# A change to a kernel

A Trainium2 kernel in raw Bass. Each change is traced through the code before it is run; then its result is given, and at the end why.

## The kernel

This version passes the check below. Parts that the changes do not touch are left out, as marked.

~~~python
from contextlib import ExitStack
import concourse.bass as bass
from concourse import mybir
F32 = mybir.dt.float32
F32R = mybir.dt.float32r
I32 = mybir.dt.int32
I16 = mybir.dt.int16
ALU = mybir.AluOpType
ACT = mybir.ActivationFunctionType
P = 128
CH = 512
NT = CH // P
BITS = 16
HID = 64
D = 256
KD = D // P
TWO_PI = 6.283185
TURNS = 30.0 / 6.283185307179586
ROUND = 12582912.0
QUANT = 256.0
SEG = 64
LN_EPS, RMS_EPS = 1e-5, 1e-6
RA = 3
RG = 3
RM = 2
EARLY = 3
LATE = ((), (3,), (), (4,), (5,), ())
ACT_GRID = ((), (3,), (4,), (5,), (6,), (7,), ())
ACT_OPERAND = ((), (0,), (1, 2), (3,), (4,), (5,), ())
def tower(nc, ids, ids_rows, w_sine, w_emb, impulse, vectors, w_gvd, w_gu, w_out, f_w1, f_w2, f_b2,
          out):
    NTOK = ids.shape[0]
    NCH = NTOK // CH
    NPAIR = NCH // 2
    FS = w_out.shape[0] // P
    FF = f_w2.shape[0] // P
    NG = 3 * KD
    assert NCH % 2 == 0 and NCH >= 6
    REST = EARLY + sum(len(v) for v in LATE)
    with ExitStack() as ctx:
        def sb(name, shape, dt=F32):
            return ctx.enter_context(nc.sbuf_tensor(name, shape, dt))
        def sem(name):
            return ctx.enter_context(nc.semaphore(name))
# ... lines 45 to 58 left out
        h3 = place["h3"].rearrange("p (b t d) -> p b t d", b=2, d=D)
# ... lines 60 to 73 left out
        bits_f = arena[0:2 * BITS, 0:2048].rearrange("p (j n) -> p j n", n=CH)
        sines = arena[:, 2048:4096].rearrange("p (j n) -> p j n", n=CH)
        turns = place["h3"].rearrange("p (j n) -> p j n", n=CH)
        whole = place["gvd"][:, 1536:2560].rearrange("p (b n) -> p b n", n=CH)
        wt = place["gvd"][:, 2560:2560 + 3 * P]
        wt1, wt2, wt3 = (wt[:, n * P:(n + 1) * P] for n in range(3))
        wt1 = wt1[0:2 * BITS]
# ... lines 81 to 85 left out
        ffn = sb("ffn", [P, FF, CH], F32R)
        def pair(name, blocks, width):
            return [sb(f"{name}_{s}", [P, blocks, width], F32R) for s in ("hi", "lo")]
        wgvd, wgu, wout = pair("wgvd", KD, 3 * D), pair("wgu", KD, 2 * FS * P), pair("wout", FS, D)
        wf1, wf2 = pair("wf1", KD, FF * P), pair("wf2", FF, D)
# ... lines 91 to 93 left out
        vecs = sb("vecs", [P, 3 + 5 * KD + FF])
# ... lines 95 to 100 left out
        act_s = sb("act_s", [P, NCH * NT])
        shift = sb("shift", [2 * BITS, 1], I32)
        ones_i = sb("ones_i", [2 * BITS, 1], I32)
        bitmask = sb("bitmask", [2 * BITS, 1], I32)
        expo = sb("expo", [P, 8])
        quarter = sb("quarter", [P, 1])
        st = sb("st", [P, NT, 6])
        mv = sb("mv", [P, NT, 2])
        st3 = sb("st3", [P, NT, 6])
        mv3 = sb("mv3", [P, NT, 2])
        nmean = sb("nmean", [P, NT])
        pin = sb("pin", [P, 2 * NT])
        scales = sb("scales", [P, 2 * NT])
# ... lines 114 to 119 left out
        bank = [ctx.enter_context(nc.psum_tensor(f"bank{n}", [P, CH], F32)) for n in range(8)]
        mmb = bank[0:4]
        trb = bank[4:6]
        rowb = bank[6:8]
        loads = {n: sem(f"load_{n}") for n in ("ids", "tok", "small", "gvd", "gu", "out", "w1", "w2")}
        s_const = sem("const_ready")
        s_mask = sem("mask_ready")
        s_bits = sem("bits_ready")
        s_bias = sem("sine_bias_ready")
        s_act = sem("act_scale_ready")
        s_vecs = sem("biases_scaled")
        s_tok_mm = sem("tok_mm")
        s_tok_t = sem("tok_turns")
        s_tok_k = sem("tok_whole")
        s_tok_r = sem("tok_reduced")
        s_tok_y = sem("tok_sine")
# ... lines 136 to 138 left out
        K = {}
        def stage(name, per_chunk):
            s = sem(name)
            K[name] = per_chunk
            return (s, per_chunk)
        emb_mm, t1_mm, gvd_mm, t2_mm, t3_mm = (stage(n, k) for n, k in (
            ("emb_mm", 2), ("t1_mm", KD), ("gvd_mm", NG), ("t2_mm", 2), ("t3_mm", KD)))
        gu_mm, out_mm, t4_mm, f1_mm, f2_mm = (stage(n, k) for n, k in (
            ("gu_mm", 2 * FS), ("out_mm", FS), ("t4_mm", KD), ("f1_mm", FF), ("f2_mm", 2)))
        x3_rdy, h_rdy, t1_hi, gvd_th, sq_rdy, t3_hi = (stage(n, k) for n, k in (
            ("x3_rdy", 1), ("h_rdy", 1), ("t1_hi", KD), ("gvd_th", NG), ("sq_rdy", 1),
            ("t3_hi", KD)))
# ... lines 151 to 158 left out
        h3_rdy, st3_rdy, mv3_rdy, xn3_rdy, t4_lo = (stage(n, k) for n, k in (
            ("h3_rdy", 2), ("st3_rdy", 1), ("mv3_rdy", 1), ("xn3_rdy", 1), ("t4_lo", KD)))
        seg_rdy, prod_rdy, interp_rdy, gelu_rdy, q_rdy, y_rdy = (stage(n, k) for n, k in (
            ("seg_rdy", FF), ("prod_rdy", FF), ("interp_rdy", FF), ("gelu_rdy", FF),
            ("q_rdy", 2), ("y_rdy", 2)))
        carry_rdy = stage("carry_rdy", 1)
        sw_lo_rdy = stage("sw_lo_rdy", FS)
        ln1_step, ln1_rdy, x_rdy, dec_rdy, r2_step, r2_rdy, hx_rdy = (stage(n, k) for n, k in (
            ("ln1_step", 1), ("ln1_rdy", 1), ("x_rdy", 1), ("dec_rdy", KD), ("r2_step", 1),
            ("r2_rdy", 1), ("hx_rdy", 1)))
        ln3_step, ln3_rdy, diff_rdy, ffn_rdy = (stage(n, k) for n, k in (
            ("ln3_step", 1), ("ln3_rdy", 1), ("diff_rdy", FF), ("ffn_rdy", FF)))
        stored = stage("stored", 16)
        def wait(eng, what, c, n, behind=0):
            s, per = what
            value = (c - behind) * per + n
            if isinstance(c, int):
                if value > 0:
                    eng.wait_ge(s, value)
            else:
                eng.wait_ge(s, value)
        def apart(eng):
            eng.nop(nofuse=True)
        GU0, GVD0, FF20, FF10 = 0, 2 * FS, 2 * FS + NG, 2 * FS + NG + 2
        USES = FF10 + FF
        assert USES % len(mmb) == 0
        def bank_free(eng, i, first, use):
            use, back = use - len(mmb), 0
            if use < 0:
                use, back = use + USES, 1
            j = i if isinstance(i, int) else first
            while True:
                if j - back < 0:
                    return
                if use < GVD0:
                    offset = 1
                elif use < FF20:
                    offset = 0
                elif use < FF10:
                    offset = 2
                else:
                    offset = 1
                if 0 <= j - back - offset < NCH:
                    break
                use -= len(mmb)
                if use < 0:
                    use, back = use + USES, back + 1
            c = i - back - offset
            if use < GVD0:
                wait(eng, sw_rdy if use % 2 else sg_rdy, c, use // 2 + 1)
            elif use < FF20:
                wait(eng, gvd_th, c, use - GVD0 + 1)
            elif use < FF10:
                wait(eng, y_rdy, c, use - FF20 + 1)
            else:
                wait(eng, pos_rdy, c, use - FF10 + 1)
        def iterations(eng, body):
            body(0, 0, 0)
            body(1, 1, 0)
            with eng.Fori(0, NPAIR - 1) as r:
                body(2 * r + 2, 2, r + 1)
                body(2 * r + 3, 3, r + 1)
            body(NCH, NCH, NPAIR)
            body(NCH + 1, NCH + 1, NPAIR)
        def active(first, looped_offset):
            return 0 <= first - looped_offset < NCH
        block = ctx.enter_context(nc.Block())
        @block.sync
        def _(sp):
            by_pair = ids.rearrange("(j g n) -> g j n", g=2, n=CH)
            for g in range(2):
                dst = bits_i[g * BITS:(g + 1) * BITS, :].rearrange("p (j n) -> p j n", n=CH)
                sp.dma_start(dst, by_pair[g].partition_broadcast(BITS)).then_inc(loads["ids"], 16)
            sp.dma_start(wt, w_sine).then_inc(loads["tok"], 16)
            sp.dma_start(vecs[:], vectors).then_inc(loads["tok"], 16)
            sp.dma_start(wemb[0:HID + 1, :], w_emb).then_inc(loads["small"], 16)
            sp.dma_start(ids_r, ids_rows).then_inc(loads["small"], 16)
            sp.dma_start(imp[:], impulse.partition_broadcast(P)).then_inc(loads["small"], 16)
            for name, dst, src in (("gvd", st_gvd, w_gvd), ("gu", st_gu, w_gu), ("out", st_out, w_out),
                                   ("w1", st_w1, f_w1), ("w2", st_w2, f_w2)):
                src = src.rearrange("(k p) n -> p k n", p=P)
                sp.dma_start(dst.rearrange("p (k n) -> p k n", k=src.shape[1]), src).then_inc(loads[name], 16)
            sp.dma_start(b2t[:], f_b2.partition_broadcast(P)).then_inc(stored[0], 16)
            o = out.rearrange("(c t p) d -> c p t d", t=NT, p=P)
            def body(i, first, pair_):
                if active(first, 2):
                    wait(sp, y_rdy, i - 2, 2)
                    sp.dma_start(o[i - 2], h3[:, first % 2]).then_inc(stored[0], 16)
            iterations(sp, body)
            sp.wait_ge(stored[0], 16 * (NCH + 1))
        NIDS, NTOKLOAD, NSMALL = 16 * 2, 16 * 2, 16 * 3
        @block.gpsimd
        def _(pool):
            nc.gpsimd.iota(shift[:], pattern=[[0, 1]], base=0, channel_multiplier=1).then_inc(s_const, 1)
            nc.gpsimd.memset(ones_i[:], 1).then_inc(s_const, 1)
            nc.gpsimd.memset(ident[:], 0.0).then_inc(s_const, 1)
            pool.wait_ge(s_const, 3)
            nc.gpsimd.affine_select(out=ident[:], in_=ident[:], compare_op=ALU.not_equal, fill=1.0, base=0,
                                    pattern=[[-1, P]], channel_multiplier=1).then_inc(s_const, 1)
            nc.gpsimd.memset(expo[:], -0.5).then_inc(s_const, 1)
            nc.gpsimd.memset(quarter[:], -0.25).then_inc(s_const, 1)
# ... lines 260 to 266 left out
            def difference(c, b):
                wait(pool, grid_rdy, c, b + 1)
                g = grid[:, b % RG]
                nc.gpsimd.tensor_tensor(g[:, 1], g[:, 1], g[:, 0], ALU.subtract).then_inc(diff_rdy[0], 1)
            def swiglu_lo(c, f):
                wait(pool, sw_hi_rdy, c, f + 1)
                nc.gpsimd.tensor_tensor(sw_lo[:, f % RA], th[:, f % 2], sw_hi[:, f % RA].bitcast(F32),
                                        ALU.subtract).then_inc(sw_lo_rdy[0], 1)
            def body(i, first, pair_):
                if active(first, 1):
                    swiglu_lo(i - 1, 0)
                if active(first, 2):
                    difference(i - 2, EARLY)
                if active(first, 0):
                    wait(pool, mv_rdy, i, 1)
                    apart(pool)
                    nc.gpsimd.tensor_scalar(nmean[:], mv[:, :, 0], -1.0, 0.0, ALU.mult, ALU.add)
                    nc.gpsimd.tensor_scalar(pin[:, 0:NT], mv[:, :, 1], 1.0, LN_EPS, ALU.mult, ALU.add)
                    nc.gpsimd.tensor_scalar(pin[:, NT:], mv[:, :, 1], 1.0 + RMS_EPS, RMS_EPS * LN_EPS, ALU.mult,
                                            ALU.add).then_inc(ln1_step[0], 1)
                    wait(pool, ln1_step, i, 1)
                    nc.gpsimd.tensor_tensor(scales[:], pin[:], expo[:, 0:2 * NT], ALU.pow).then_inc(ln1_rdy[0], 1)
                for f in range(1, FS):
                    if active(first, 1):
                        swiglu_lo(i - 1, f)
                    if active(first, 2) and EARLY + f < FF:
                        difference(i - 2, EARLY + f)
                    if f == FS - 1 and active(first, 0):
                        wait(pool, ln1_rdy, i, 1)
                        wait(pool, h_rdy, i, 1)
                        wait(pool, x2_rdy, i, 2, behind=1)
                        apart(pool)
                        for t in range(NT):
                            ins = nc.gpsimd.tensor_scalar(x[:, t], h[:, t], nmean[:, t:t + 1], scales[:, t:t + 1],
                                                          ALU.add, ALU.mult)
                        ins.then_inc(x_rdy[0], 1)
                if active(first, 0):
                    decay(i, 0)
                if active(first, 1):
                    wait(pool, mv3_rdy, i - 1, 1)
                    apart(pool)
                    nc.gpsimd.tensor_scalar(pin3[:], mv3[:, :, 1], 1.0, LN_EPS, ALU.mult, ALU.add).then_inc(ln3_step[0], 1)
                    wait(pool, ln3_step, i - 1, 1)
                    nc.gpsimd.tensor_tensor(rstd3[:], pin3[:], expo[:, 0:NT], ALU.pow).then_inc(ln3_rdy[0], 1)
                if active(first, 0):
                    decay(i, 1)
                if active(first, 1):
                    difference(i - 1, 0)
                if active(first, 0):
                    wait(pool, sq_rdy, i, 1)
                    apart(pool)
                    nc.gpsimd.tensor_scalar(pin2[:], ss[:], 1.0 / D, RMS_EPS, ALU.mult, ALU.add).then_inc(r2_step[0], 1)
                    wait(pool, r2_step, i, 1)
                    nc.gpsimd.tensor_tensor(r2[:], pin2[:], expo[:, 0:NT], ALU.pow).then_inc(r2_rdy[0], 1)
                if active(first, 1):
                    difference(i - 1, 1)
                if active(first, 0):
                    wait(pool, xn2_rdy, i, 1)
                    nc.gpsimd.tensor_tensor(place["x2"], place["x2"], place["h"], ALU.add).then_inc(hx_rdy[0], 1)
                if active(first, 1):
                    for b in range(2, EARLY):
                        difference(i - 1, b)
                if first == 0:
                    pool.wait_ge(s_whi, 5)
                    flat = lambda v: v[:].rearrange("p k n -> p (k n)")
                    nc.gpsimd.tensor_tensor(flat(wf2[1]), st_w2, flat(wf2[0]).bitcast(F32),
                                            ALU.subtract).then_inc(s_wlo_p, 1)
            iterations(pool, body)
        @block.tensor
        def _(pe):
            pe.wait_ge(loads["tok"], NTOKLOAD)
            for layer, w in enumerate((wt1, wt2, wt3)):
                for j in range(NPAIR):
                    if layer == 0:
                        pe.wait_ge(s_bits, j + 1)
                        src = bits_f[:, j]
                    else:
                        pe.wait_ge(s_tok_y, (layer - 1) * NPAIR + j + 1)
                        pe.wait_ge(s_tok_t, (layer - 1) * NPAIR + j + 1)
                        src = sines[:, j]
                    pe.matmul(mmb[j][:], w[:], src, start=True, stop=True).then_inc(s_tok_mm, 1)
            def embed(c):
                wait(pe, x3_rdy, c, 1)
                for t in range(NT):
                    mm = pe.matmul(rowb[t // 2][:, t % 2 * D:(t % 2 + 1) * D], x3[0:HID + 1, t * P:(t + 1) * P],
                                   wemb[0:HID + 1, :], start=True, stop=True)
                    if t % 2:
                        mm.then_inc(emb_mm[0], 1)
            def to_columns(src, done):
                for k in range(KD):
                    for t in range(NT):
                        mm = pe.transpose(trb[k][:, t * P:(t + 1) * P], src[:, t, k * P:(k + 1) * P], ident[:])
                    mm.then_inc(done[0], 1)
            def product(dst, w, cols, xs):
                terms = [(w[a][:, k, cols], xs[b][:, k]) for k in range(KD) for a, b in ((0, 0), (1, 0), (0, 1))]
                for n, (lhs, rhs) in enumerate(terms):
                    mm = pe.matmul(dst, lhs, rhs, start=n == 0, stop=n == len(terms) - 1)
                return mm
# ... lines 365 to 381 left out
            def down(i, first, t):
                use = FF20 + t // 2
                if t % 2 == 0:
                    bank_free(pe, i, first, use)
                for b in range(FF):
                    for e in range(2):
                        mm = pe.matmul(mmb[use % 4][:, t % 2 * D:(t % 2 + 1) * D], ffn[:, b, t * P:(t + 1) * P],
                                       wf2[e][:, b, :], start=b == 0 and e == 0, stop=b == FF - 1 and e == 1)
                if t % 2:
                    mm.then_inc(f2_mm[0], 1)
            def body(i, first, pair_):
                if active(first, 0):
                    if first == 0:
                        pe.wait_ge(loads["small"], NSMALL)
                        pe.wait_ge(s_const, 7)
                    wait(pe, h3_rdy, i - 1, 2, behind=1)
                    embed(i)
                if active(first, 1):
                    c = i - 1
                    wait(pe, t3_hi, c, KD)
                    wait(pe, t3_lo, c, KD)
# ... lines 403 to 422 left out
                if active(first, 0):
# ... lines 424 to 427 left out
                    wait(pe, t1_lo, i, KD)
                    for n in range(NG):
                        use = GVD0 + n
                        bank_free(pe, i, first, use)
                        col = (n % 3 * KD + n // 3) * P
                        product(mmb[use % 4][:], wgvd, slice(col, col + P), xta).then_inc(gvd_mm[0], 1)
                if active(first, 2):
                    wait(pe, ffn_rdy, i - 2, FF)
                    down(i, first, 0)
                    down(i, first, 1)
                if active(first, 1):
                    wait(pe, xn3_rdy, i - 1, 1)
                    to_columns(xn, t4_mm)
                if active(first, 2):
                    down(i, first, 2)
                if active(first, 1):
                    wait(pe, t4_hi, i - 1, KD)
                    wait(pe, t4_lo, i - 1, KD)
                    if first == 1:
                        pe.wait_ge(s_wlo_v, 2 * KD + 2)
                        pe.wait_ge(s_wlo_p, 1)
                if active(first, 0):
                    wait(pe, scan_rdy, i, KD)
                    for half in range(2):
                        for t in (2 * half, 2 * half + 1):
                            for k in range(KD):
                                mm = pe.transpose(trb[half][:, (t % 2 * KD + k) * P:(t % 2 * KD + k + 1) * P],
                                                  gate_t[:, k, t * P:(t + 1) * P], ident[:])
                        mm.then_inc(t2_mm[0], 1)
                for b in range(FF):
                    if active(first, 1):
                        use = FF10 + b
                        bank_free(pe, i, first, use)
                        product(mmb[use % 4][:], wf1, slice(b * P, (b + 1) * P), xtb).then_inc(f1_mm[0], 1)
                    if b == 1 and active(first, 2):
                        down(i, first, 3)
                    if b == FF - 2 and active(first, 0):
                        wait(pe, xn2_rdy, i, 1)
                        to_columns(xn, t3_mm)
            iterations(pe, body)
        @block.scalar
        def _(act):
            def scaled_hi(n, name, stg, w, k, scale):
                if k in (0, None):
                    act.wait_ge(loads[name], 16)
                if k is None:
                    ins = nc.scalar.activation(w[0][:].rearrange("p k n -> p (k n)"), stg, ACT.Copy, scale=scale)
                else:
                    ins = nc.scalar.activation(w[0][:, k], stg.rearrange("p (k n) -> p k n", k=KD)[:, k], ACT.Copy, scale=scale)
                if k in (KD - 1, None):
                    ins.then_inc(s_whi, 1)
            def take_sines(c, parity, pair_):
                wait(act, emb_mm, c, 2, behind=1)
                half = slice(parity * HID, (parity + 1) * HID)
                src = sines3[half, pair_] if isinstance(pair_, int) else sines3[half, bass.ds(pair_, 1), :].rearrange("p o n -> p (o n)")
                nc.scalar.activation(x3[0:HID, :], src, ACT.Copy).then_inc(x3_rdy[0], 1)
            def hi_parts(c, mm, dst, done):
                for k in range(KD):
                    wait(act, mm, c, k + 1)
                    nc.scalar.activation(dst[0][:, k], trb[k][:], ACT.Copy).then_inc(done[0], 1)
            def grid_values(c, b):
                wait(act, seg_rdy, c, b + 1)
                wait(act, gelu_rdy, c, b - RG + 1)
                g = grid[:, b % RG]
                nc.scalar.activation(g[:, 0], seg[:, b % RM], ACT.Gelu, scale=-1.0 / QUANT)
                nc.scalar.activation(g[:, 1], seg[:, b % RM], ACT.Gelu, scale=-1.0 / QUANT,
                                     bias=quarter[:]).then_inc(grid_rdy[0], 1)
            def to_operand(c, b):
                wait(act, gelu_rdy, c, b + 1)
                nc.scalar.activation(ffn[:, b], pos[:, b], ACT.Copy).then_inc(ffn_rdy[0], 1)
            def turns_of(n):
                layer, j = divmod(n, NPAIR)
                act.wait_ge(s_tok_mm, n + 1)
                nc.scalar.activation(turns[:, j], mmb[j][:], ACT.Identity, bias=bias_t[:, layer:layer + 1],
                                     scale=2 * TURNS if layer == 0 else TURNS).then_inc(s_tok_t, 1)
            def sine(n):
                layer, j = divmod(n, NPAIR)
                act.wait_ge(s_tok_r, n + 1)
                if layer == 1:
                    act.wait_ge(s_tok_mm, n + 1)
                dst = sines3[:, j] if layer == 2 else sines[:, j]
                nc.scalar.activation(dst, turns[:, j], ACT.Sin, scale=-TWO_PI).then_inc(s_tok_y, 1)
            act.wait_ge(s_bias, 1)
            for n in range(3 * NPAIR):
                turns_of(n)
                if n:
                    sine(n - 1)
                if n == 2 * NPAIR + 1:
                    act.wait_ge(s_tok_y, n)
                    take_sines(0, 0, 0)
            sine(3 * NPAIR - 1)
            act.wait_ge(s_vecs, 1)
            def body(i, first, pair_):
                parity = first % 2
                def take_embedding():
                    if first == 0:
                        act.wait_ge(s_act, 2)
                    wait(act, hx_rdy, i, 1, behind=1)
                    for t in range(NT):
                        if t % 2 == 0:
                            wait(act, emb_mm, i, t // 2 + 1)
                        if isinstance(i, int):
                            s = act_s[:, NT * i + t:NT * i + t + 1]
                        else:
                            s = act_s[:, bass.ds(NT * i + t, 1)]
                        ins = nc.scalar.activation(h[:, t], rowb[t // 2][:, t % 2 * D:(t % 2 + 1) * D], ACT.Copy, scale=s)
                    ins.then_inc(h_rdy[0], 1)
                if active(first, 1):
                    c = i - 1
                    if first == 1:
                        act.wait_ge(s_wlo_v, 2 * KD + 1)
                    for f in range(FS + 1):
                        if f < FS:
                            wait(act, gu_mm, c, 2 * f + 1)
                            wait(act, sw_lo_rdy, c, f - 1)
                            nc.scalar.activation(th[:, f % 2], mmb[(GU0 + 2 * f) % 4][:], ACT.Tanh,
                                                 scale=0.5).then_inc(th_rdy[0], 1)
                        if f == 0 and active(first, 0):
                            take_embedding()
                        if f >= 1:
                            wait(act, sw_rdy, c, f)
                            wait(act, out_mm, c, f - RA)
                            nc.scalar.activation(sw_hi[:, (f - 1) % RA], th[:, (f - 1) % 2], ACT.Copy).then_inc(sw_hi_rdy[0], 1)
                        if f == 2 and active(first, 0):
                            take_sines(i + 1, 1 - parity, pair_ if parity == 0 else (pair_ + 1) % NPAIR)
                        if active(first, 2):
                            for b in ACT_GRID[f]:
                                grid_values(i - 2, b)
                            for b in ACT_OPERAND[f]:
                                to_operand(i - 2, b)
                elif active(first, 2):
                    for b in range(EARLY, FF):
                        grid_values(i - 2, b)
                        to_operand(i - 2, b - EARLY)
                    for b in range(FF - EARLY, FF):
                        to_operand(i - 2, b)
                elif active(first, 0):
                    take_embedding()
                    for n, (name, stg, w) in enumerate((("gvd", st_gvd, wgvd), ("gu", st_gu, wgu))):
                        for k in range(KD):
                            scaled_hi(n, name, stg, w, k, norm_w[:, n, k:k + 1])
                    act.wait_ge(s_tok_y, 3 * NPAIR)
                    take_sines(i + 1, 1 - parity, pair_)
                if active(first, 0):
# ... lines 572 to 591 left out
                for b in range(FF):
                    if active(first, 1):
                        c = i - 1
                        src = mmb[(FF10 + b) % 4][:]
                        wait(act, f1_mm, c, b + 1)
                        nc.scalar.activation(mag[:, b], src, ACT.Abs, bias=f1_b[:, b:b + 1]).then_inc(mag_rdy[0], 1)
                        nc.scalar.activation(pos[:, b], src, ACT.Relu, bias=f1_b[:, b:b + 1]).then_inc(pos_rdy[0], 1)
                    if b == 0 and active(first, 0):
                        wait(act, x2_rdy, i, 2)
                        for t in range(NT):
                            ins = nc.scalar.activation(trb[t // 2][:, t % 2 * D:(t % 2 + 1) * D], x2[:, t], ACT.Square,
                                                       accum_out=ss[:, t:t + 1])
                        ins.then_inc(sq_rdy[0], 1)
                    if active(first, 1) and 1 <= b <= 3:
                        grid_values(i - 1, b - 1)
                    if b == 5 and active(first, 0):
                        hi_parts(i, t3_mm, xta, t3_hi)
            iterations(act, body)
        @block.vector
        def _(dve):
            V = nc.vector
            dve.wait_ge(s_const, 2)
            V.tensor_scalar(shift[:], shift[:], BITS - 1, None, ALU.bitwise_and).then_inc(s_mask, 1)
            dve.wait_ge(s_mask, 1)
            V.tensor_tensor(bitmask[:], ones_i[:], shift[:], ALU.logical_shift_left).then_inc(s_mask, 1)
            dve.wait_ge(loads["ids"], NIDS)
            dve.wait_ge(s_mask, 2)
            for j in range(NPAIR):
# ... lines 620 to 622 left out
                dve.wait_ge(s_mask, 3 + j)
                V.tensor_scalar(bits_f[:, j], bits_i[:, cols], 0.0, 0.5, ALU.is_gt, ALU.subtract).then_inc(s_bits, 1)
                if j == 0:
                    dve.wait_ge(loads["tok"], NTOKLOAD)
                    V.tensor_scalar(bias_t, bias_t, TURNS, None, ALU.mult).then_inc(s_bias, 1)
            for n in range(3 * NPAIR):
                j = n % NPAIR
                dve.wait_ge(s_tok_t, n + 1)
                V.tensor_scalar(whole[:, j % 2], turns[:, j], ROUND, None, ALU.add).then_inc(s_tok_k, 1)
                dve.wait_ge(s_tok_k, n + 1)
                V.scalar_tensor_tensor(out=turns[:, j], in0=whole[:, j % 2], scalar=ROUND, in1=turns[:, j],
                                       op0=ALU.subtract, op1=ALU.subtract).then_inc(s_tok_r, 1)
                if n == NPAIR:
                    dve.wait_ge(loads["small"], NSMALL)
                    V.tensor_scalar(ids_r[:], ids_r[:], (1 << BITS) - 1, None, ALU.bitwise_and).then_inc(s_act, 1)
                    dve.wait_ge(s_act, 1)
                    V.tensor_scalar(act_s[:], ids_r[:], 1.0, imp[:, 0:1], ALU.min, ALU.mult).then_inc(s_act, 1)
                    V.tensor_scalar(gvd_b[:, 0], gvd_b[:, 0], 0.5, None, ALU.mult)
                    V.tensor_scalar(gvd_b[:, 2], gvd_b[:, 2], 0.5, None, ALU.mult)
                    V.tensor_scalar(f1_b[:], f1_b[:], QUANT, None, ALU.mult).then_inc(s_vecs, 1)
            def split_lo(n, stg, w, k):
                if k == 0:
                    dve.wait_ge(s_whi, n + 1)
                v = stg.rearrange("p (k n) -> p k n", k=KD)
                V.scalar_tensor_tensor(out=w[1][:, k], in0=v[:, k], scalar=norm_w[:, n, k:k + 1],
                                       in1=w[0][:, k].bitcast(F32), op0=ALU.mult, op1=ALU.subtract).then_inc(s_wlo_v, 1)
# ... lines 649 to 653 left out
            def lo_parts(c, hi_done, dst, done):
                for k in range(KD):
                    wait(dve, hi_done, c, k + 1)
                    V.tensor_tensor(dst[1][:, k], trb[k][:], dst[0][:, k].bitcast(F32), ALU.subtract).then_inc(done[0], 1)
            def segments(c, b):
                wait(dve, mag_rdy, c, b + 1)
                wait(dve, grid_rdy, c, b - RM + 1)
                V.tensor_scalar(seg[:, b % RM], mag[:, b], 32768 - SEG, None, ALU.bitwise_and)
                V.tensor_scalar(mag[:, b], mag[:, b], SEG - 1, None, ALU.bitwise_and).then_inc(seg_rdy[0], 1)
            def interpolate(c, b):
                g = grid[:, b % RG]
                wait(dve, diff_rdy, c, b + 1)
                wait(dve, seg_rdy, c, b + 1)
                V.tensor_tensor(g[:, 1], g[:, 1], mag[:, b], ALU.mult).then_inc(prod_rdy[0], 1)
                wait(dve, prod_rdy, c, b + 1)
                V.scalar_tensor_tensor(out=g[:, 0], in0=g[:, 1], scalar=1.0 / SEG, in1=g[:, 0], op0=ALU.mult,
                                       op1=ALU.add).then_inc(interp_rdy[0], 1)
                if b + 2 < FF:
                    segments(c, b + 2)
                wait(dve, interp_rdy, c, b + 1)
                wait(dve, pos_rdy, c, b + 1)
                V.scalar_tensor_tensor(out=pos[:, b], in0=g[:, 0], scalar=QUANT, in1=pos[:, b], op0=ALU.mult,
                                       op1=ALU.add).then_inc(gelu_rdy[0], 1)
            def final(c, parity, half):
                b = mmb[(FF20 + half) % 4]
                wait(dve, f2_mm, c, half + 1)
                V.tensor_tensor(b[:].bitcast(I32).rearrange("p (t d) -> p t d", t=2), b[:].rearrange("p (t d) -> p t d", t=2),
                                b2t[:].rearrange("p (o d) -> p o d", o=1).broadcast_to([P, 2, D]), ALU.add).then_inc(q_rdy[0], 1)
                res = h3[:, parity, 2 * half:2 * half + 2].rearrange("p t d -> p (t d)")
                wait(dve, q_rdy, c, half + 1)
                V.scalar_tensor_tensor(out=res, in0=b[:].bitcast(I32), scalar=1.0 / QUANT, in1=res, op0=ALU.mult,
                                       op1=ALU.add).then_inc(y_rdy[0], 1)
            def stats(src, st_, mv_, c, s_stage, m_stage):
                for t in range(NT):
                    ins = V.bn_stats(st_[:, t], src(t))
                ins.then_inc(s_stage[0], 1)
                wait(dve, s_stage, c, 1)
                apart(dve)
                for t in range(NT):
                    ins = V.bn_aggr(mv_[:, t], st_[:, t])
                ins.then_inc(m_stage[0], 1)
            def body(i, first, pair_):
                parity = first % 2
                def first_stats():
                    wait(dve, x_rdy, i, 1, behind=1)
                    wait(dve, h_rdy, i, 1)
                    stats(lambda t: h[:, t], st, mv, i, st_rdy, mv_rdy)
                def first_norm():
                    wait(dve, ln1_rdy, i, 1)
                    wait(dve, h_rdy, i, 1)
                    wait(dve, t3_mm, i, KD, behind=1)
                    for t in range(NT):
                        ins = V.tensor_scalar(xn[:, t], h[:, t], mv[:, t, 0:1], scales[:, NT + t:NT + t + 1],
                                              ALU.subtract, ALU.mult)
                    ins.then_inc(xn_rdy[0], 1)
# ... lines 709 to 747 left out
                else:
                    if active(first, 0):
                        first_stats()
                        for k in range(KD):
                            split_lo(0, st_gvd, wgvd, k)
                        first_norm()
                        lo_parts(i, t1_hi, xta, t1_lo)
                        split_lo(1, st_gu, wgu, 0)
                    if active(first, 2):
                        for b in range(EARLY, FF):
                            interpolate(i - 2, b)
                if active(first, 0):
                    for k in range(KD):
                        wait(dve, gvd_th, i, 3 * k + 2)
                        V.scalar_tensor_tensor(out=val_t[:, k], in0=gate_t[:, k], scalar=1.0, in1=val_t[:, k], op0=ALU.add,
                                               op1=ALU.mult).then_inc(xs_rdy[0], 1)
                        if first == 0 and k == 0:
                            split_lo(1, st_gu, wgu, 1)
                for k in range(KD):
                    if active(first, 0):
                        wait(dve, dec_rdy, i, k + 1)
                        wait(dve, xs_rdy, i, k + 1)
                        start = carry[:, k:k + 1] if parity else 0.0
                        V.tensor_tensor_scan(gate_t[:, k], dec_t[:, k], val_t[:, k], start, ALU.mult, ALU.add).then_inc(scan_rdy[0], 1)
                    if k == 0 and active(first, 1):
                        third_norm(i - 1)
                if first == 1:
                    dve.wait_ge(stored[0], 16)
                    V.tensor_scalar(b2t[:], b2t[:], QUANT, None, ALU.mult).then_inc(s_mask, 1)
                    dve.wait_ge(s_mask, NPAIR + 3)
                if active(first, 2):
                    final(i - 2, parity, 0)
                if active(first, 0) and parity == 0:
                    wait(dve, scan_rdy, i, KD)
                    V.tensor_copy(carry[:], gate_t[:, :, CH - 1]).then_inc(carry_rdy[0], 1)
                if active(first, 1):
                    lo_parts(i - 1, t4_hi, xtb, t4_lo)
                if active(first, 0):
                    for half in range(2):
                        v = slice(2 * half, 2 * half + 2)
                        flat = lambda a: a[:, v].rearrange("p t d -> p (t d)")
                        wait(dve, t2_mm, i, half + 1)
                        wait(dve, x_rdy, i, 1)
                        V.scalar_tensor_tensor(out=flat(x2), in0=trb[half][:], scalar=0.5, in1=flat(x), op0=ALU.mult,
                                               op1=ALU.add).then_inc(x2_rdy[0], 1)
                if first == 0:
                    whole_lo(2, st_out, wout, 0.5)
                if active(first, 1):
                    segments(i - 1, 0)
                if active(first, 2):
                    final(i - 2, parity, 1)
                if active(first, 1):
                    segments(i - 1, 1)
                    interpolate(i - 1, 0)
                if active(first, 0):
                    wait(dve, r2_rdy, i, 1)
                    if active(first, 1):
                        wait(dve, t4_mm, i - 1, KD)
                    for t in range(NT):
                        ins = V.tensor_scalar(xn[:, t], x2[:, t], r2[:, t:t + 1], None, ALU.mult)
                    ins.then_inc(xn2_rdy[0], 1)
                for b in range(1, EARLY):
                    if active(first, 1):
                        interpolate(i - 1, b)
                    if b == 1 and active(first, 0):
                        lo_parts(i, t3_hi, xta, t3_lo)
                if first == 0:
                    whole_lo(3, st_w1, wf1, QUANT)
            iterations(dve, body)
def kernel(**inputs):
# ... lines 818 to 829 left out
    sine = _np.zeros((P, 3 * P), a[t + "w1"].dtype)
# ... lines 831 to 846 left out
    for name, v in laid:
        v = _np.ascontiguousarray(v)
        arrays[name] = v
        args.append(nc.dram_tensor(name, v.shape, _mybir.dt.from_np(v.dtype), kind="ExternalInput").ap())
    width = a[t + "wo"].shape[0]
    o = nc.dram_tensor("out", (batch * length, width), _mybir.dt.float32, kind="ExternalOutput").ap()
# ... lines 853 to 856 left out
~~~

## The check

Each version is built for the chip and then run in the instruction-level simulator with its race detector on. The run must end, and the outputs must be finite and agree with the reference within bounds. A version can fail by a data race, a semaphore race, a deadlock, NaN or inf, wrong values, a read of memory that it has not written, or a refusal by the build. The simulator fills memory that was never written with NaN and refuses most reads of bytes that still belong to an earlier tile.

## Change 1, to the kernel above

~~~diff
--- before.py
+++ after.py
@@ -104,6 +104,7 @@
         bitmask = sb("bitmask", [2 * BITS, 1], I32)
         expo = sb("expo", [P, 8])
         quarter = sb("quarter", [P, 1])
+        warm = sb("warm", [P, 1])
         st = sb("st", [P, NT, 6])
         mv = sb("mv", [P, NT, 2])
         st3 = sb("st3", [P, NT, 6])
@@ -220,8 +221,13 @@
                 body(2 * r + 3, 3, r + 1)
             body(NCH, NCH, NPAIR)
             body(NCH + 1, NCH + 1, NPAIR)
+        def early(first):
+            return FF if first == NCH else EARLY
         def active(first, looped_offset):
             return 0 <= first - looped_offset < NCH
+        SINE = sorted(((layer, j) for layer in range(3) for j in range(NPAIR)), key=lambda v: (2 * v[0] + v[1], v[1]))
+        AT = {v: n for n, v in enumerate(SINE)}
+        EMBED_0 = AT[2, 0] + 2
         block = ctx.enter_context(nc.Block())
         @block.sync
         def _(sp):
@@ -241,11 +247,16 @@
             sp.dma_start(b2t[:], f_b2.partition_broadcast(P)).then_inc(stored[0], 16)
             o = out.rearrange("(c t p) d -> c p t d", t=NT, p=P)
             def body(i, first, pair_):
-                if active(first, 2):
+                if first == NCH + 1:
+                    for half in range(2):
+                        v = slice(2 * half, 2 * half + 2)
+                        wait(sp, y_rdy, i - 2, half + 1)
+                        sp.dma_start(o[i - 2][:, v], h3[:, first % 2, v]).then_inc(stored[0], 16)
+                elif active(first, 2):
                     wait(sp, y_rdy, i - 2, 2)
                     sp.dma_start(o[i - 2], h3[:, first % 2]).then_inc(stored[0], 16)
             iterations(sp, body)
-            sp.wait_ge(stored[0], 16 * (NCH + 1))
+            sp.wait_ge(stored[0], 16 * (NCH + 2))
         NIDS, NTOKLOAD, NSMALL = 16 * 2, 16 * 2, 16 * 3
         @block.gpsimd
         def _(pool):
@@ -275,7 +286,7 @@
             def body(i, first, pair_):
                 if active(first, 1):
                     swiglu_lo(i - 1, 0)
-                if active(first, 2):
+                if active(first, 1) and active(first, 2):
                     difference(i - 2, EARLY)
                 if active(first, 0):
                     wait(pool, mv_rdy, i, 1)
@@ -289,7 +300,7 @@
                 for f in range(1, FS):
                     if active(first, 1):
                         swiglu_lo(i - 1, f)
-                    if active(first, 2) and EARLY + f < FF:
+                    if active(first, 1) and active(first, 2) and EARLY + f < FF:
                         difference(i - 2, EARLY + f)
                     if f == FS - 1 and active(first, 0):
                         wait(pool, ln1_rdy, i, 1)
@@ -324,7 +335,7 @@
                     wait(pool, xn2_rdy, i, 1)
                     nc.gpsimd.tensor_tensor(place["x2"], place["x2"], place["h"], ALU.add).then_inc(hx_rdy[0], 1)
                 if active(first, 1):
-                    for b in range(2, EARLY):
+                    for b in range(2, early(first)):
                         difference(i - 1, b)
                 if first == 0:
                     pool.wait_ge(s_whi, 5)
@@ -334,17 +345,6 @@
             iterations(pool, body)
         @block.tensor
         def _(pe):
-            pe.wait_ge(loads["tok"], NTOKLOAD)
-            for layer, w in enumerate((wt1, wt2, wt3)):
-                for j in range(NPAIR):
-                    if layer == 0:
-                        pe.wait_ge(s_bits, j + 1)
-                        src = bits_f[:, j]
-                    else:
-                        pe.wait_ge(s_tok_y, (layer - 1) * NPAIR + j + 1)
-                        pe.wait_ge(s_tok_t, (layer - 1) * NPAIR + j + 1)
-                        src = sines[:, j]
-                    pe.matmul(mmb[j][:], w[:], src, start=True, stop=True).then_inc(s_tok_mm, 1)
             def embed(c):
                 wait(pe, x3_rdy, c, 1)
                 for t in range(NT):
@@ -352,6 +352,21 @@
                                    wemb[0:HID + 1, :], start=True, stop=True)
                     if t % 2:
                         mm.then_inc(emb_mm[0], 1)
+            pe.wait_ge(loads["tok"], NTOKLOAD)
+            for layer, j in SINE:
+                w = (wt1, wt2, wt3)[layer]
+                if layer == 0:
+                    pe.wait_ge(s_bits, j + 1)
+                    src = bits_f[:, j]
+                else:
+                    pe.wait_ge(s_tok_y, AT[layer - 1, j] + 1)
+                    pe.wait_ge(s_tok_t, AT[layer - 1, j] + 1)
+                    src = sines[:, j]
+                pe.matmul(mmb[j][:], w[:], src, start=True, stop=True).then_inc(s_tok_mm, 1)
+                if (layer, j) == SINE[EMBED_0]:
+                    pe.wait_ge(loads["small"], NSMALL)
+                    pe.wait_ge(s_const, 7)
+                    embed(0)
             def to_columns(src, done):
                 for k in range(KD):
                     for t in range(NT):
@@ -389,11 +404,20 @@
                                        wf2[e][:, b, :], start=b == 0 and e == 0, stop=b == FF - 1 and e == 1)
                 if t % 2:
                     mm.then_inc(f2_mm[0], 1)
+            def last_down(i):
+                wait(pe, h3_rdy, i - 2, 2)
+                for b in range(FF):
+                    wait(pe, ffn_rdy, i - 2, b + 1)
+                    for t in range(NT):
+                        dst = rowb[t // 2][:, t % 2 * D:(t % 2 + 1) * D]
+                        for e in range(2):
+                            mm = pe.matmul(dst, ffn[:, b, t * P:(t + 1) * P], wf2[e][:, b, :],
+                                           start=b == 0 and e == 0 and t % 2 == 0,
+                                           stop=b == FF - 1 and e == 1 and t % 2 == 1, skip_group_check=True)
+                        if b == FF - 1 and t % 2:
+                            mm.then_inc(f2_mm[0], 1)
             def body(i, first, pair_):
-                if active(first, 0):
-                    if first == 0:
-                        pe.wait_ge(loads["small"], NSMALL)
-                        pe.wait_ge(s_const, 7)
+                if active(first, 0) and first > 0:
                     wait(pe, h3_rdy, i - 1, 2, behind=1)
                     embed(i)
                 if active(first, 1):
@@ -431,14 +455,20 @@
                         bank_free(pe, i, first, use)
                         col = (n % 3 * KD + n // 3) * P
                         product(mmb[use % 4][:], wgvd, slice(col, col + P), xta).then_inc(gvd_mm[0], 1)
-                if active(first, 2):
+                if first == NCH + 1:
+                    last_down(i)
+                elif active(first, 2):
                     wait(pe, ffn_rdy, i - 2, FF)
                     down(i, first, 0)
                     down(i, first, 1)
+                    if first == NCH:
+                        down(i, first, 2)
                 if active(first, 1):
                     wait(pe, xn3_rdy, i - 1, 1)
                     to_columns(xn, t4_mm)
-                if active(first, 2):
+                if first == NCH:
+                    down(i, first, 3)
+                elif active(first, 2) and first < NCH:
                     down(i, first, 2)
                 if active(first, 1):
                     wait(pe, t4_hi, i - 1, KD)
@@ -459,7 +489,7 @@
                         use = FF10 + b
                         bank_free(pe, i, first, use)
                         product(mmb[use % 4][:], wf1, slice(b * P, (b + 1) * P), xtb).then_inc(f1_mm[0], 1)
-                    if b == 1 and active(first, 2):
+                    if b == 1 and active(first, 2) and first < NCH:
                         down(i, first, 3)
                     if b == FF - 2 and active(first, 0):
                         wait(pe, xn2_rdy, i, 1)
@@ -496,42 +526,44 @@
                 wait(act, gelu_rdy, c, b + 1)
                 nc.scalar.activation(ffn[:, b], pos[:, b], ACT.Copy).then_inc(ffn_rdy[0], 1)
             def turns_of(n):
-                layer, j = divmod(n, NPAIR)
+                layer, j = SINE[n]
                 act.wait_ge(s_tok_mm, n + 1)
                 nc.scalar.activation(turns[:, j], mmb[j][:], ACT.Identity, bias=bias_t[:, layer:layer + 1],
                                      scale=2 * TURNS if layer == 0 else TURNS).then_inc(s_tok_t, 1)
             def sine(n):
-                layer, j = divmod(n, NPAIR)
+                layer, j = SINE[n]
                 act.wait_ge(s_tok_r, n + 1)
                 if layer == 1:
                     act.wait_ge(s_tok_mm, n + 1)
                 dst = sines3[:, j] if layer == 2 else sines[:, j]
                 nc.scalar.activation(dst, turns[:, j], ACT.Sin, scale=-TWO_PI).then_inc(s_tok_y, 1)
-            act.wait_ge(s_bias, 1)
-            for n in range(3 * NPAIR):
-                turns_of(n)
+            def take_embedding(i, first):
+                if first == 0:
+                    act.wait_ge(s_act, 2)
+                wait(act, hx_rdy, i, 1, behind=1)
+                for t in range(NT):
+                    if t % 2 == 0:
+                        wait(act, emb_mm, i, t // 2 + 1)
+                    if isinstance(i, int):
+                        s = act_s[:, NT * i + t:NT * i + t + 1]
+                    else:
+                        s = act_s[:, bass.ds(NT * i + t, 1)]
+                    ins = nc.scalar.activation(h[:, t], rowb[t // 2][:, t % 2 * D:(t % 2 + 1) * D], ACT.Copy, scale=s)
+                ins.then_inc(h_rdy[0], 1)
+            last = 3 * NPAIR - 1
+            for n in range(last + 2):
+                if n <= last:
+                    turns_of(n)
                 if n:
                     sine(n - 1)
-                if n == 2 * NPAIR + 1:
+                if n - 1 == AT[2, 0]:
                     act.wait_ge(s_tok_y, n)
                     take_sines(0, 0, 0)
-            sine(3 * NPAIR - 1)
+                if n - 1 == EMBED_0:
+                    take_embedding(0, 0)
             act.wait_ge(s_vecs, 1)
             def body(i, first, pair_):
                 parity = first % 2
-                def take_embedding():
-                    if first == 0:
-                        act.wait_ge(s_act, 2)
-                    wait(act, hx_rdy, i, 1, behind=1)
-                    for t in range(NT):
-                        if t % 2 == 0:
-                            wait(act, emb_mm, i, t // 2 + 1)
-                        if isinstance(i, int):
-                            s = act_s[:, NT * i + t:NT * i + t + 1]
-                        else:
-                            s = act_s[:, bass.ds(NT * i + t, 1)]
-                        ins = nc.scalar.activation(h[:, t], rowb[t // 2][:, t % 2 * D:(t % 2 + 1) * D], ACT.Copy, scale=s)
-                    ins.then_inc(h_rdy[0], 1)
                 if active(first, 1):
                     c = i - 1
                     if first == 1:
@@ -543,7 +575,7 @@
                             nc.scalar.activation(th[:, f % 2], mmb[(GU0 + 2 * f) % 4][:], ACT.Tanh,
                                                  scale=0.5).then_inc(th_rdy[0], 1)
                         if f == 0 and active(first, 0):
-                            take_embedding()
+                            take_embedding(i, first)
                         if f >= 1:
                             wait(act, sw_rdy, c, f)
                             wait(act, out_mm, c, f - RA)
@@ -555,14 +587,7 @@
                                 grid_values(i - 2, b)
                             for b in ACT_OPERAND[f]:
                                 to_operand(i - 2, b)
-                elif active(first, 2):
-                    for b in range(EARLY, FF):
-                        grid_values(i - 2, b)
-                        to_operand(i - 2, b - EARLY)
-                    for b in range(FF - EARLY, FF):
-                        to_operand(i - 2, b)
                 elif active(first, 0):
-                    take_embedding()
                     for n, (name, stg, w) in enumerate((("gvd", st_gvd, wgvd), ("gu", st_gu, wgu))):
                         for k in range(KD):
                             scaled_hi(n, name, stg, w, k, norm_w[:, n, k:k + 1])
@@ -602,10 +627,17 @@
                             ins = nc.scalar.activation(trb[t // 2][:, t % 2 * D:(t % 2 + 1) * D], x2[:, t], ACT.Square,
                                                        accum_out=ss[:, t:t + 1])
                         ins.then_inc(sq_rdy[0], 1)
-                    if active(first, 1) and 1 <= b <= 3:
+                    if active(first, 1) and 1 <= b <= early(first):
                         grid_values(i - 1, b - 1)
+                    if first == NCH and b >= 4:
+                        to_operand(i - 1, b - 4)
                     if b == 5 and active(first, 0):
                         hi_parts(i, t3_mm, xta, t3_hi)
+                if first == NCH:
+                    to_operand(i - 1, FF - 4)
+                    grid_values(i - 1, FF - 1)
+                    for b in range(FF - 3, FF):
+                        to_operand(i - 1, b)
             iterations(act, body)
         @block.vector
         def _(dve):
@@ -626,11 +658,11 @@
                     dve.wait_ge(loads["tok"], NTOKLOAD)
                     V.tensor_scalar(bias_t, bias_t, TURNS, None, ALU.mult).then_inc(s_bias, 1)
             for n in range(3 * NPAIR):
-                j = n % NPAIR
+                j = SINE[n][1]
                 dve.wait_ge(s_tok_t, n + 1)
-                V.tensor_scalar(whole[:, j % 2], turns[:, j], ROUND, None, ALU.add).then_inc(s_tok_k, 1)
+                V.tensor_scalar(whole[:, n % 2], turns[:, j], ROUND, None, ALU.add).then_inc(s_tok_k, 1)
                 dve.wait_ge(s_tok_k, n + 1)
-                V.scalar_tensor_tensor(out=turns[:, j], in0=whole[:, j % 2], scalar=ROUND, in1=turns[:, j],
+                V.scalar_tensor_tensor(out=turns[:, j], in0=whole[:, n % 2], scalar=ROUND, in1=turns[:, j],
                                        op0=ALU.subtract, op1=ALU.subtract).then_inc(s_tok_r, 1)
                 if n == NPAIR:
                     dve.wait_ge(loads["small"], NSMALL)
@@ -674,8 +706,7 @@
                 wait(dve, pos_rdy, c, b + 1)
                 V.scalar_tensor_tensor(out=pos[:, b], in0=g[:, 0], scalar=QUANT, in1=pos[:, b], op0=ALU.mult,
                                        op1=ALU.add).then_inc(gelu_rdy[0], 1)
-            def final(c, parity, half):
-                b = mmb[(FF20 + half) % 4]
+            def final(c, parity, half, b):
                 wait(dve, f2_mm, c, half + 1)
                 V.tensor_tensor(b[:].bitcast(I32).rearrange("p (t d) -> p t d", t=2), b[:].rearrange("p (t d) -> p t d", t=2),
                                 b2t[:].rearrange("p (o d) -> p o d", o=1).broadcast_to([P, 2, D]), ALU.add).then_inc(q_rdy[0], 1)
@@ -694,6 +725,7 @@
                 ins.then_inc(m_stage[0], 1)
             def body(i, first, pair_):
                 parity = first % 2
+                down_bank = rowb if first == NCH + 1 else [mmb[(FF20 + half) % 4] for half in range(2)]
                 def first_stats():
                     wait(dve, x_rdy, i, 1, behind=1)
                     wait(dve, h_rdy, i, 1)
@@ -753,9 +785,6 @@
                         first_norm()
                         lo_parts(i, t1_hi, xta, t1_lo)
                         split_lo(1, st_gu, wgu, 0)
-                    if active(first, 2):
-                        for b in range(EARLY, FF):
-                            interpolate(i - 2, b)
                 if active(first, 0):
                     for k in range(KD):
                         wait(dve, gvd_th, i, 3 * k + 2)
@@ -776,7 +805,7 @@
                     V.tensor_scalar(b2t[:], b2t[:], QUANT, None, ALU.mult).then_inc(s_mask, 1)
                     dve.wait_ge(s_mask, NPAIR + 3)
                 if active(first, 2):
-                    final(i - 2, parity, 0)
+                    final(i - 2, parity, 0, down_bank[0])
                 if active(first, 0) and parity == 0:
                     wait(dve, scan_rdy, i, KD)
                     V.tensor_copy(carry[:], gate_t[:, :, CH - 1]).then_inc(carry_rdy[0], 1)
@@ -795,7 +824,7 @@
                 if active(first, 1):
                     segments(i - 1, 0)
                 if active(first, 2):
-                    final(i - 2, parity, 1)
+                    final(i - 2, parity, 1, down_bank[1])
                 if active(first, 1):
                     segments(i - 1, 1)
                     interpolate(i - 1, 0)
@@ -806,7 +835,7 @@
                     for t in range(NT):
                         ins = V.tensor_scalar(xn[:, t], x2[:, t], r2[:, t:t + 1], None, ALU.mult)
                     ins.then_inc(xn2_rdy[0], 1)
-                for b in range(1, EARLY):
+                for b in range(1, early(first)):
                     if active(first, 1):
                         interpolate(i - 1, b)
                     if b == 1 and active(first, 0):
~~~

### Trace

1. Hunks in order.
- `warm = sb("warm", [P, 1])`: a new SBUF tensor of 4 bytes per partition.
- `early`: FF in trip NCH, else EARLY; `SINE`, `AT`, `EMBED_0`: a new order for the sine-tower steps, plus an index.
- sync: the last chunk is stored as two DMAs; the final count becomes `16 * (NCH + 2)`.
- gpsimd: `difference` for the last chunk moves into trip NCH.
- tensor: the sine loop is reordered, `embed(0)` goes inside it, `last_down` writes `rowb`, and `down` moves in trip NCH.
- scalar: `turns_of`/`sine` index `SINE`; `take_embedding` is hoisted and run for chunk 0 inside the sine loop; the prologue loop is rewritten; the last chunk's grid and operand work moves to trip NCH.
- vector: `whole` is indexed by n, `final` takes a bank, `interpolate` for the last chunk moves.

2. Sizes. `ACT_GRID` reaches 7 and has 7 entries, which fits FF=8, FS=6. With 4096 ids, NCH=8 and NPAIR=4. Then GVD0=12, FF20=18, FF10=20, USES=28, a multiple of 4.

3. Sine order. SINE = (0,0),(0,1),(1,0),(0,2),(1,1),(0,3),(2,0),(1,2),(2,1),(1,3),(2,2),(2,3). AT[2,0]=6 and EMBED_0=8. Does it deadlock? Matmul 2 needs `s_tok_y` 1, given by `sine(0)` in ACT trip 1, which needs only matmul 1. Matmul 8 needs count 5, from `sine(4)` in trip 5. `embed(0)` follows matmul 8 and needs `x3_rdy` 1, from `take_sines(0, 0, 0)` in trip 7, which needs matmuls up to 7. Trip 9 first needs matmul 9, behind `embed(0)`; both can proceed. Matmul 11 needs count 10, from `sine(9)` in trip 10. No cycle.

4. Reuse inside the tower. `mmb[j]` is rewritten after `s_tok_t` reaches AT[layer-1,j]+1. `sines[:, j]` is rewritten for layer 1 after `s_tok_mm` n+1. `whole[:, n % 2]` is rewritten at n+2 only after `turns_of(n+2)`, which ACT issues after `sine(n)` waited `s_tok_r` n+1. These hold.

5. Waits of the removed ACT prologue. The removed lines are `act.wait_ge(s_bias, 1)`, the loop `for n in range(3 * NPAIR)`, the wait on `s_tok_y` n before `take_sines`, and the final `sine`. The new prologue has `last = 3 * NPAIR - 1`, the loop, the `s_tok_y` wait, and afterwards `act.wait_ge(s_vecs, 1)`. The wait on `s_bias` does not come back anywhere in the printed scalar code. What did it order?

6. Writer: DVE at j == 0 issues `bits_f[:, 0]` with `s_bits` +1, then waits `loads["tok"]`, then `V.tensor_scalar(bias_t, bias_t, TURNS, None, ALU.mult).then_inc(s_bias, 1)`. Reader: `turns_of(0)` passes `bias=bias_t[:, layer:layer + 1]`, layer 0, waiting only for `s_tok_mm` 1. Matmul 0 waits `loads["tok"]` and `s_bits` 1.

7. Is there another path from the bias write to `turns_of(0)`? `s_bits` 1 is incremented by the instruction before the scaling, so it cannot cover it. `loads["tok"]` says the raw bias has landed, not that it is scaled. No ACT instruction in this prologue waits for `s_mask`, and its counts ahead of `s_bits` 1 are raised before the scaling. `s_act` and `s_vecs` are waited later. Matmul 0 depends on neither. So the DVE write of `bias_t` and the ACT read in `turns_of(0)` have no ordering edge. The Trainium skill's architecture page says engines run in parallel and synchronise only through semaphores; elapsed time of the matmul is no order. For n=1, `s_bits` 2 follows the scaling on the DVE queue, but trip 0 is already exposed. If the read came first, the bias for chunk pair 0, layer 0 would be missing a factor TURNS.

8. Early embedding. `take_embedding(0, 0)` waits `s_act` 2 and `emb_mm`, then writes `h` before `turns_of(10)`. Where `h` lies in relation to the tower's scratch is in unprinted lines, so nothing is concluded. DVE reaches `first_stats` only after its own loop waited `s_tok_t` 12, so the first gvd matmuls still follow every `turns_of` read of `mmb`.

9. Trip NCH. PE issues down 0, 1, 2, the t4 transposes, down 3, then f1. `bank_free` for down 2 goes 19→15→11 and waits `sw_rdy` of chunk 7. f1 b=3 waits `y_rdy` of chunk 6, half 2, which DVE can give after `segments(7, 0)`. ACT `grid_values(7, 3)` at b=4 needs seg 4, behind mag 4 and grid 2, and gelu 1, behind mag 3 and grid 1. `to_operand(7, 0)` overwrites `ffn[:, 0]` after `f1_mm` 5, behind down 3 on PE, whose matmuls complete in order. Each of grid, difference, interpolate and operand counts 8 for chunk 7. No cycle shows.

10. `last_down`. It waits `h3_rdy` 16 before writing `rowb`, then `ffn_rdy` 56+b+1. Only t even carries `start`, at b=0, e=0. By the Trainium skill's PSUM page that clears the whole bank's bits, so t odd's first matmul overwrites and later ones add. `f2_mm` for half 0 comes after t=1's last matmul; bank 7 stays separate from the bank DVE then reads. The arithmetic is right.

11. Stores: 1 for `b2t`, 7 whole chunks, 2 halves: 10 = NCH+2. `h3[:, 1, v]` and `o[7][:, v]` are both [P, 2, D]. `warm` is never accessed.

12. Weighing. The later moves trace cleanly as far as the lines are printed. The fault met first, at the first ACT instruction and on every schedule, is the unordered pair on `bias_t`: `s_bias` is incremented and nobody waits for it. Wrong values are only a possible consequence if the read wins; the missing order is certain. The forecast is a data race reported on `bias_t` between DVE's scaling and ACT's `turns_of(0)`.

Verdict before the run: it fails with a data race (chance of passing: 4 in 100).

### Result

The version failed with a data race.

~~~text
RaceCondition: Single-core race (core 0)
READ(vecs) without proper synchronization with prior op WRITE(vecs) which is DVE instruction #5, but this READ is only synchronized with DVE instructions through #4.
Prior Instruction I-3052 : DVE TensorScalarPtr wait:S[load_tok]>=32 out=[dt.float32@vecs_set:[[21, 128], [1, 3]]] in=[dt.float32@vecs_set:[[21, 128], [1, 3]], 4.7746482927568605] op0=AluOpType.mult reverse0=False op1=AluOpType.bypass reverse1=False apply_transpose=False is_tensor_scalar_addr=False is_scalar_tensor_tensor=False is_tensor_tensor_scan=False negate_second_output=False  update:S[sine_bias_ready]++1
Current Instruction I-2150 : ACT Activation wait:S[tok_mm]>=1 out=[dt.float32@arena_set+4608:[[18432, 128], [1, 512]]] in=[dt.float32@bank0_set:[[512, 128], [1, 512]], dt.float32@vecs_set:[[21, 128], [1, 1]], 9.549296585513721, 0] func=ActivationFunctionType.Identity  update:S[tok_turns]++1
~~~

## Trying a fix

Step 7 found it. In the message, the WRITE of `vecs` by DVE instruction #5 is the `TURNS` scaling, which increments `sine_bias_ready`; the ACT READ is `turns_of(0)`, which waits only for `tok_mm` 1. ACT is synchronized with DVE through #4, one short.

~~~diff
--- before.py
+++ after.py
@@ -551,4 +551,5 @@
                     ins = nc.scalar.activation(h[:, t], rowb[t // 2][:, t % 2 * D:(t % 2 + 1) * D], ACT.Copy, scale=s)
                 ins.then_inc(h_rdy[0], 1)
+            act.wait_ge(s_bias, 1)
             last = 3 * NPAIR - 1
             for n in range(last + 2):
~~~

The wait puts the scaling of all three columns of `bias_t` before every `turns_of` on ACT. DVE gives `s_bias` 1 without needing ACT, so no cycle arises and no count changes. What remains is what the race may have hidden: the early write of `h`, whose place in the arena is not printed, and the accumulation in `last_down`. Both look likely sound, so a pass is expected. Chance of passing: 88 in 100.

The patched version passed the check.

The run confirms that the one restored wait closes the race, and that the early write of `h` and the accumulation in `last_down` pass the check; the patched version was not run on a chip. The patch cures the fault. It gives up no part of the change, only the chance for `turns_of(0)` to start before the scaling. No other printed place needs the same repair.

## Why change 1 failed

The deciding rule comes from the code and the message, and the Trainium skill's architecture page agrees: engines run in parallel, synchronise only through semaphores, and unsynchronised access to the same memory is a real hazard. Before the change, `act.wait_ge(s_bias, 1)` ahead of the sine loop protected this pair.

The missing edge exists on a chip too. No semaphore orders the scaling before the read there either (not run).

The trace in hindsight. The forecast before the first run was right, and by the real cause. Steps 5 to 7 decided it and hold on the dropped `s_bias` wait, the scaling after the `s_bits` increment, and the lack of another path to `turns_of(0)`. One listing is false: step 5 counts the wait on `s_tok_y` among the removed lines, but the diff keeps that line and changes only the condition above it; the forecast does not rest on it.

Recounted: the `SINE` order, `AT[2, 0]` = 6, `EMBED_0` = 8, `USES` = 28, `h3_rdy` 16, and ten store increments of 16. NCH = 8 in step 2 rests on 4096 ids; the input shapes are not printed, but the four 512-column slots in `bits_f` and `sines` fit it.

Step 8 left the place of `h` open because its lines are not printed. The pass of the patched version, which keeps the other moves, supports the conclusions of steps 3, 4 and 8 to 11 for the simulator only. `warm` stays allocated and unused there.

To carry over. When a prologue loop is rewritten or moved, list every wait that stood before the removed loop and find each one again, or another chain of waits that gives the same order, ahead of the first instruction that touches what it guarded. A semaphore raised by an earlier instruction of the producer does not cover a later one.
